# A change to a kernel

A Trainium2 kernel in raw Bass. Each change is traced through the code before it is run; then its result is given, and at the end why.

## The inputs

From the reference program:

~~~python
kernel_name = 'mk_gps_d2_gnn_r16_a771d1'
~~~

The reference program's inputs, by name, type and shape:

~~~text
x: float32 [625, 1024]
src: int32 [20000]
dst: int32 [20000]
edge_type_8: int32 [20000]
L0_gnn_weight: float32 [8, 1024, 1024]
L0_gnn_root: float32 [1024, 1024]
L0_gnn_bias: float32 [1024]
L0_gnn_w_gate: float32 [2048, 1024]
L0_gnn_b_gate: float32 [1024]
L0_mix_Wq: float32 [1024, 1024]
L0_mix_bq: float32 [1024]
L0_mix_Wk: float32 [1024, 1024]
L0_mix_bk: float32 [1024]
L0_mix_Wv: float32 [1024, 1024]
L0_mix_bv: float32 [1024]
L0_mix_Wo: float32 [1024, 1024]
L0_mix_bo: float32 [1024]
L0_ffn_q_nw: float32 [255, 1024]
L0_ffn_q_nb: float32 [255]
L0_ffn_q_w1: float32 [256, 1024, 16]
L0_ffn_q_b1: float32 [256, 16]
L0_ffn_q_w2: float32 [256, 16, 1024]
L0_ffn_q_b2: float32 [256, 1024]
L0_ffn_k_nw: float32 [255, 1024]
L0_ffn_k_nb: float32 [255]
L0_ffn_k_w1: float32 [256, 1024, 16]
L0_ffn_k_b1: float32 [256, 16]
L0_ffn_k_w2: float32 [256, 16, 1024]
L0_ffn_k_b2: float32 [256, 1024]
L0_ffn_v_nw: float32 [255, 1024]
L0_ffn_v_nb: float32 [255]
L0_ffn_v_w1: float32 [256, 1024, 16]
L0_ffn_v_b1: float32 [256, 16]
L0_ffn_v_w2: float32 [256, 16, 1024]
L0_ffn_v_b2: float32 [256, 1024]
L0_ffn_f_nw: float32 [255, 1024]
L0_ffn_f_nb: float32 [255]
L0_ffn_f_w1: float32 [256, 1024, 16]
L0_ffn_f_b1: float32 [256, 16]
L0_ffn_f_w2: float32 [256, 16, 1024]
L0_ffn_f_b2: float32 [256, 1024]
L1_gnn_W: float32 [1024, 1024]
L1_gnn_b: float32 [1024]
L1_mix_Wq: float32 [1024, 1024]
L1_mix_bq: float32 [1024]
L1_mix_Wk: float32 [1024, 1024]
L1_mix_bk: float32 [1024]
L1_mix_Wv: float32 [1024, 1024]
L1_mix_bv: float32 [1024]
L1_mix_Wo: float32 [1024, 1024]
L1_mix_bo: float32 [1024]
L1_ffn_index_b: int32 [128]
L1_ffn_index_t: int32 [128]
L1_ffn_sw1: float32 [512, 1024]
L1_ffn_sb1: float32 [512]
L1_ffn_sw2: float32 [512, 1024]
L1_ffn_sb2: float32 [512]
L1_ffn_sw3: float32 [1024, 512]
L1_ffn_sb3: float32 [1024]
L1_ffn_s_ln_g: float32 [512]
L1_ffn_s_ln_b: float32 [512]
L1_ffn_sg_w: float32 [1, 1024]
L1_ffn_sg_b: float32 [1]
L1_ffn_eg_w: float32 [8, 1024]
L1_ffn_eg_b: float32 [8]
L1_ffn_exp_bias: float32 [8]
L1_ffn_ew1: float32 [8, 512, 1024]
L1_ffn_eb1: float32 [8, 512]
L1_ffn_ew2: float32 [8, 512, 1024]
L1_ffn_eb2: float32 [8, 512]
L1_ffn_ew3: float32 [8, 1024, 512]
L1_ffn_eb3: float32 [8, 1024]
L1_ffn_sel_ln_g: float32 [512]
L1_ffn_sel_ln_b: float32 [512]
~~~

## The kernel

This version passes the check below. Parts that the changes do not touch are left out, as marked.

~~~python
from contextlib import ExitStack
import numpy as np
import concourse.bass as bass
from concourse import mybir
F32 = mybir.dt.float32
BF16 = mybir.dt.bfloat16
F32R = mybir.dt.float32r
I32 = mybir.dt.int32
U32 = mybir.dt.uint32
U16 = mybir.dt.uint16
F16 = mybir.dt.float16
ALU = mybir.AluOpType
ACT = mybir.ActivationFunctionType
AX_X = mybir.AxisListType.X
N = 625
T = 125
NT = N // T
HC = 313
NC2 = 2 * HC
D = 1024
P = 128
KC = D // P
R = 8
# ... lines 24 to 28 left out
LEAVES = 256
LEAF_W = 16
DEPTH = 8
GROUP_LEAVES = P // LEAF_W
GROUPS = LEAVES // GROUP_LEAVES
STEPS = GROUPS + NT - 1
# ... lines 35 to 37 left out
HID = 512
HK = HID // P
RING = 8
# ... lines 41 to 45 left out
COLS = {}
_at = 0
# ... lines 48 to 54 stand in the diff
    _at += _n
NCOLS = _at
# ... lines 57 to 64 stand in the diff
BESIDE = [("q0", m) for m in range(4, 8)] + [("o0", m) for m in range(8)] + [("root", m) for m in range(8)]
def packs_beside(name, m):
    if (name, m) not in BESIDE:
        return range(0)
    at = BESIDE.index((name, m))
    return range(at * PACKS // len(BESIDE), (at + 1) * PACKS // len(BESIDE))
AT, SLOT, JOB = {}, [], {}
def _job(name, i, slot):
    AT[name, i] = len(SLOT)
    JOB.setdefault(name, len(SLOT))
    SLOT.append(slot)
_next = 0
# ... lines 77 to 87 stand in the diff
                     ("coef", 1), ("scat", 8)]):
    for _i in range(_n):
# ... lines 90 to 97 left out
        if (_name, _i) == ("gate_x", 1):
            _job("sums", 0, _next)
# ... lines 100 to 108 stand in the diff
class Count:
    def __init__(self, n=0):
# ... lines 111 to 113 left out
    def next(self, by=1):
        self.n += by
        return self.now()
    def now(self):
        return self.turn + self.n if not isinstance(self.turn, int) else self.n + self.turn
    def before(self, n):
# ... lines 120 to 128 left out
def gps_kernel(nc, x_tok, xT, wts, tree_w, tree_b2, tree_tab, edges, cols, mix_rows, head_rows, tree, ident_in, gate_cols, gate_rows, eb12, eb3,
# ... lines 130 to 132 left out
    with ctx:
# ... lines 134 to 139 left out
        def sem(name):
# ... lines 141 to 147 stand in the diff
        asum = sb("asum", [P, NT, NC2])
        tmp_a = sb("tmp_a", [P, 1024])
        tmp_b = sb("tmp_b", [P, 1024])
        mu = sb("mu", [P, NC2])
        rstd = sb("rstd", [P, NC2])
        ident = sb("ident", [P, P])
        ones = sb("ones", [P, P])
        col = sb("col", [P, NCOLS])
        tree_sb = sb("tree_sb", [P, 2, LEAVES], BF16)
# ... lines 157 to 159 left out
        iota_n = sb("iota_n", [P, NC2])
# ... lines 161 to 163 left out
        def tok(b):
            return big[0:T, b, :].rearrange("p (t d) -> p t d", t=NT)
        X, XN, B2, B3, B4, B5, B6 = (feat(i) for i in range(7))
# ... lines 167 to 207 left out
        def halves(ap):
            return ap.rearrange("p (h c) -> p h c", h=2)
        def pair(j, rows=P):
# ... lines 211 to 213 left out
        product_ready = sem("product_ready")
        psum_free = [sem(f"psum_free{i}") for i in range(PAIRS)]
        operands_ready = sem("operands_ready")
# ... lines 217 to 247 left out
        out_ready = sem("out_ready")
# ... lines 249 to 260 stand in the diff
        xn_back = sem("xn_back")
# ... lines 262 to 284 stand in the diff
        onehot = small[:, 18:26]
# ... lines 286 to 295 left out
        leaf_c = small[0:T, 88:93]
        key_c = small[0:T, 93:98]
        rank_c = small[0:T, 98:103]
        cnt = small[:, 103:105]
        upto = small[:, 105:107]
# ... lines 301 to 306 left out
        mix_rows_sb = [big[0:1, 4, 0:2048], big[0:1, 5, 0:2048]]
        bd = big[:, 6, 3040:3040 + KC * P].rearrange("p (h c) -> p h c", h=KC)
# ... lines 309 to 316 stand in the diff
        moe_x = big[:, 3, 3072:4096].rearrange("p (k m) -> p k m", k=KC)
        hot_tok = big[0:T, 3, 4096:4096 + NT * P].rearrange("p (t m) -> p t m", t=NT)
# ... lines 319 to 333 left out
        def await_taken(eng, n):
            for s in range(PAIRS):
                if uses(n, s):
                    eng.wait_ge(psum_free[s], uses(n, s))
        def await_one(eng, n):
            eng.wait_ge(psum_free[SLOT[n]], uses(n, SLOT[n]) + 1)
# ... lines 340 to 395 left out
        def _(pool):
# ... lines 397 to 418 left out
            pool.dma_start(X, xT).then_inc(x_in, 16)
            await_taken(pool, JOB["ln0_back4"] + 1)
            pool.dma_start(xn_dram, XN).then_inc(xn_spilled, 16)
            pool.wait_ge(xn_rows_spilled, 16)
            await_taken(pool, JOB["kv0"] + KC)
            pool.dma_start(tok(3), xn_rows_dram).then_inc(xn_rows_back, 16)
            await_taken(pool, AT["o0", KC - 1] + 1)
            pool.dma_start(res_dram, X).then_inc(res_spilled, 16)
# ... lines 427 to 431 left out
            def bias_rows(layer):
# ... lines 433 to 489 stand in the diff
            for dst, src in moe_loads:
                pool.dma_start(dst, src).then_inc(rows_in, 16)
        @block.tensor
        def _(pe):
# ... lines 494 to 496 left out
            def mm(o, lhsT, rhs, start, stop, inc=None):
                ins = pe.matmul(o, lhsT, rhs, start=start, stop=stop)
                if inc is not None:
                    ins.then_inc(inc, 1)
                elif held[0]:
                    ins.then_inc(pieces_used, held[0])
                    held[0] = 0
                return ins
            def begin(n=None):
                n = job.n if n is None else n
                if uses(n, SLOT[n]):
                    pe.wait_ge(psum_free[SLOT[n]], job.before(n))
                return ps[SLOT[n]]
            def taken_all():
                await_taken(pe, job.n)
# ... lines 512 to 516 left out
            def feature_major(lhs_rhs, between=()):
                acc = begin(job.n + len(between))
                last = len(lhs_rhs) - 1
                for k, (lhsT, rhs) in enumerate(lhs_rhs):
                    for h in range(2):
                        mm(acc[0:lhsT.free_size(), 512 * h:512 * h + HC], lhsT,
                           rhs[:, HC * h:HC * (h + 1)], k == 0, k == last,
                           product_ready if (k, h) == (last, 1) else None)
                    if k < len(between):
                        count_pack(between[k])
                job.next()
# ... lines 528 to 538 left out
            def weight_block(act, n_out=8, name=None):
                for m in range(n_out):
                    w = next_piece()
                    feature_major([(w[:, P * k:P * (k + 1)], act[:, k, :]) for k in range(KC)],
                                  packs_beside(name, m))
                    held[0] += 1
# ... lines 545 to 585 left out
            def turn_back(b, t):
                acc = begin()
                for k in range(KC):
                    at = 512 * (k // 4) + T * (k % 4)
                    ins = pe.transpose(acc[:, at:at + T], tok(b)[:, t, P * k:P * (k + 1)], ident[0:T, 0:T])
                ins.then_inc(product_ready, 1)
                job.next()
# ... lines 593 to 645 left out
            for r in range(R):
# ... lines 647 to 651 left out
                for m in range(KC):
# ... lines 653 to 657 left out
                    for k in range(KC):
                        for w, part in ((high, 0), (high, 1), (low, 0)):
                            for h in range(2):
                                at = NC2 * k + HC * h
# ... lines 662 to 667 left out
            pe.wait_ge(operands_ready, stage("u"))
# ... lines 669 to 689 stand in the diff
                mm(acc[:, 1:2], tri, cnt[:, 1:2], False, True)
                for lt in range(2):
# ... lines 692 to 708 stand in the diff
                    acc = begin()
# ... lines 710 to 716 left out
                def output(parity, behind):
                    n = job.n - behind
                    pe.wait_ge(psum_free[SLOT[n]], job.before(n) + 1)
# ... lines 720 to 726 left out
                pe.wait_ge(operands_ready, stage(f"plan_{f}"))
# ... lines 728 to 737 left out
                for step in range(LOOPED, STEPS):
                    if step + 1 < STEPS:
# ... lines 740 to 756 stand in the diff
            for t in range(NT):
                await_one(pe, JOB["scores"] + t)
                acc = begin()
                for k in range(NT):
                    at = T * k if k < 4 else 512
                    ins = pe.transpose(acc[0:T, at:at + T], probs[:, t, T * k:T * (k + 1)],
                                       ident[0:T, 0:T])
# ... lines 764 to 780 stand in the diff
            for t in range(NT):
                acc = begin()
                for s in range(NT):
                    at = T * s if s < 4 else 512
                    ins = pe.transpose(acc[0:T, at:at + T], asum[0:T, s, T * t:T * (t + 1)],
                                       ident[0:T, 0:T])
                ins.then_inc(product_ready, 1)
# ... lines 788 to 795 left out
            pe.wait_ge(operands_ready, stage("x_mixed1"))
# ... lines 797 to 881 left out
        def _(act):
# ... lines 883 to 939 left out
            def tree_steps(f):
                func = ACT.Gelu if f == "f" else ACT.Relu
                fi = "qkvf".index(f)
                job = Count(JOB[f"steps_{f}"])
                def hidden(step, parity):
                    g = act.value_load(plan[0:1, fi, 0, bass.ds(step, 1)], min_val=0, max_val=GROUPS - 1)
                    act.wait_ge(product_ready, job.now() + 1)
                    act.activation(hid[:, parity, :], ps[SLOT[job.n]][:, 0:T], func,
                                   bias=col[:, bass.ds(g + COLS[f"{f}_b1"], 1)]).then_inc(from_scalar, 1)
                act.wait_ge(operands_ready, stage(f"plan_{f}"))
                hidden(0, 0)
                job.n += 1
                with act.Fori(0, LOOPED // UNROLL) as i:
                    job.enter(i, 2 * UNROLL)
                    for u in range(UNROLL):
                        hidden(i * UNROLL + (u + 1), (u + 1) % 2)
                        job.n += 2
                job.leave(LOOPED // UNROLL - 1, 2 * UNROLL)
                for step in range(LOOPED + 1, STEPS):
                    hidden(step, step % 2)
                    job.n += 2
# ... lines 961 to 970 stand in the diff
                for t in range(NT + 2):
                    if t < NT:
                        root_of_var(t)
# ... lines 974 to 980 stand in the diff
                act.activation(halves(dst[:, m, :]), halves(out_ready_at(j)[:])[:, :, 0:HC], ACT.Identity,
                               bias=col[:, COLS[bias] + m:COLS[bias] + m + 1]).then_inc(psum_free[SLOT[j]], 1)
            for m in range(KC):
                take_block("gate_x", m, B3, "gate_b")
            await_taken(act, JOB["gate_x"] + KC + 1)
            act.dma_start(gate_dram, B3).then_inc(gate_spilled, 16)
# ... lines 987 to 1009 left out
            for r in range(R):
# ... lines 1011 to 1018 left out
                else:
                    act.wait_ge(counts_done, 1)
                    act.dma_start(B4, res_dram).then_inc(res_back, 16)
                    act.dma_start(B6, xn_dram).then_inc(xn_back, 16)
# ... lines 1023 to 1025 left out
            for k in range(KC):
                act.wait_ge(to_scalar, told.next())
# ... lines 1028 to 1038 stand in the diff
            act.activation(dis, dis, ACT.Sqrt).then_inc(from_scalar, 1)
            mix_tokens(1)
# ... lines 1041 to 1044 left out
            for c in range(HK):
                j = JOB["shared"] + 2 * c
                act.wait_ge(product_ready, j + 1)
                if c >= 2:
                    out_taken(j - 3)
                act.activation(halves((tmp_a, tmp_b)[c % 2][:, 0:NC2]), pair(j), ACT.Silu,
                               bias=col[:, COLS["sb1"] + c:COLS["sb1"] + c + 1]).then_inc(psum_free[SLOT[j]], 1)
# ... lines 1052 to 1070 left out
        def _(v):
            job = Count()
            heard = Count()
            def product(rows=P):
                v.wait_ge(product_ready, job.now() + 1)
                p = pair(job.n, rows)
                job.next()
                return p
            def wide(rows=P):
                v.wait_ge(product_ready, job.now() + 1)
                p = ps[SLOT[job.n]][0:rows, :]
                job.next()
                return p
            def freed():
                return psum_free[SLOT[job.n - 1]]
            def scalar_done():
                v.wait_ge(from_scalar, heard.next())
            def bias(name, k=0):
                return col[:, COLS[name] + k:COLS[name] + k + 1]
# ... lines 1090 to 1190 left out
            def mix_query(layer, m):
                p = product()
                scalar_done()
                at = KC * (2 * layer + 1) + m
                v.scalar_tensor_tensor(halves(B2[:, m, :]), p, shifted[:, at:at + 1],
                                       halves(buffer(m)[:, 0:NC2]), ALU.add, ALU.max).then_inc(freed(), 1)
            def mix_apply(layer):
# ... lines 1198 to 1200 left out
                v.reciprocal(mu[0:HEADS, :], mu[0:HEADS, :]).then_inc(operands_ready, 1)
                for hp in range(KC):
                    v.wait_ge(psum_free[SLOT[job.n]], uses(job.n, SLOT[job.n]) + 1)
# ... lines 1204 to 1234 stand in the diff
                turn = turns[:, 0:GROUPS]
# ... lines 1236 to 1242 stand in the diff
                for k in range(NT - 1):
                    v.scalar_tensor_tensor(spare[k % 2], ends, float(T * (k + 1)), so_far, ALU.is_ge,
# ... lines 1245 to 1254 left out
                v.tensor_tensor(tile, iota_n[0:1, 0:STEPS], group, ALU.subtract)
# ... lines 1256 to 1270 stand in the diff
                def hidden(g, tile, parity):
                    scalar_done()
                    v.scalar_tensor_tensor(hid[:, 2 + parity, :], leaf_sorted[f][:, bass.ds(tile * T, T)],
                                           col[:, bass.ds(g + COLS["row_leaf"], 1)], hid[:, parity, :],
# ... lines 1275 to 1284 stand in the diff
                    heard.enter(i, UNROLL)
                    tile = load(1, i * UNROLL)
                    for u in range(UNROLL):
                        step = i * UNROLL + (u + 1)
                        after = load(1, step)
                        hidden(load(0, step), after, (u + 1) % 2)
                        output(tile)
                        v.drain()
                        tile = after
                job.leave(LOOPED // UNROLL - 1, 2 * UNROLL)
                heard.leave(LOOPED // UNROLL - 1, UNROLL)
                for step in range(LOOPED, STEPS):
                    if step + 1 < STEPS:
# ... lines 1298 to 1312 stand in the diff
            v.tensor_copy(edge_f, edge_i)
# ... lines 1314 to 1479 left out
            for m in range(KC):
# ... lines 1481 to 1485 left out
                v.tensor_tensor(X[:, m, :], B5[:, m, :], B4[:, m, :], ALU.add)
# ... lines 1487 to 1513 stand in the diff
                v.tensor_copy(probs[:, t, HC:N], s[:, 1, 0:N - HC])
# ... lines 1515 to 1520 left out
                v.reciprocal(row_sum[:, t:t + 1], row_sum[:, t:t + 1])
# ... lines 1522 to 1527 stand in the diff
                              p[:, 0:4 * T].rearrange("p (k c) -> p k c", k=4))
                v.tensor_copy(probsT[:, 4, T * t:T * (t + 1)], p[:, 512:512 + T]).then_inc(freed(), 1)
            for m in range(KC):
                add_product(XN, m)
            v.drain()
# ... lines 1533 to 1550 stand in the diff
            norm("ln2", 2)
            v.tensor_reduce(dis, asum[0:T, :, 0:N], AX_X, ALU.add)
# ... lines 1553 to 1563 left out
            ins.then_inc(operands_ready, 1)
# ... lines 1565 to 1727 left out
            v.engine_nop().then_inc(out_ready, 1)
# ... lines 1729 to 1736 left out
def columns(vec):
    return vec.reshape(-1, P).T
def tree_pieces(w1, w2):
    first = by_output(w1.transpose(1, 0, 2).reshape(D, LEAVES * LEAF_W))
    return interleave(first, by_row(w2.reshape(LEAVES * LEAF_W, D)))
def tree_tables():
# ... lines 1743 to 1750 stand in the diff
    return out
def tree_matrix():
    m = np.zeros((LEAVES, LEAVES), np.float32)
    for leaf in range(LEAVES):
        node = 0
        for level in range(DEPTH):
            right = leaf >> (DEPTH - 1 - level) & 1
            m[node, leaf] = 1.0 if right else -1.0
            node = 2 * node + 1 + right
    return m
def kernel(**a):
# ... lines 1762 to 1792 left out
    tables = {k: columns(v) for k, v in parts.items()}
    for f in "qkvf":
        tables[f"{f}_nb"] = columns(padded(a[f"L0_ffn_{f}_nb"]))
# ... lines 1796 to 1801 stand in the diff
    n_edges = a["src"].shape[0]
# ... lines 1803 to 1827 left out
    first = 8 + 8 * R + 16 + 32 + 6
# ... lines 1829 to 1833 left out
~~~

## The check

Each version is built for the chip and then run in the instruction-level simulator with its race detector on. The run must end, and the outputs must be finite and agree with the reference within bounds. A version can fail by a data race, a semaphore race, a deadlock, NaN or inf, wrong values, a read of memory that it has not written, or a refusal by the build. The simulator fills memory that was never written with NaN and refuses most reads of bytes that still belong to an earlier tile. The race detector takes semaphore waits and drains, with what follows from them, as order. Queue order serves between TensorE's matmuls and transposes, except in the row-tile case below; on another engine it does not order a compute instruction's write after an earlier compute instruction's read, whatever the distance. It also counts as data races, when nothing orders them, two engines on one PSUM bank and 32-partition quadrant, reads included; two matmuls from different row tiles of one tiling mode into one bank and quadrant; and two Pool instructions in which different Q7 cores both read or both write the same 16 partitions, the cores being counted from each operand's start partition. A wait on an engine's compute instruction covers its earlier compute instructions. Most reads of SBUF or PSUM bytes last written under another tensor's name are refused, padding included.

## Change 1, to the kernel above

~~~diff
--- before.py
+++ after.py
@@ -48,7 +48,7 @@
 for _name, _n in [("gnn0_b", 8), ("gate_b", 8), ("mix0_bq", 8), ("mix0_bo", 8),
                   ("q_nb", 2), ("k_nb", 2), ("v_nb", 2), ("f_nb", 2),
                   ("q_b1", GROUPS), ("k_b1", GROUPS), ("v_b1", GROUPS), ("f_b1", GROUPS),
-                  ("row_leaf", GROUPS),
+                  ("row_leaf", GROUPS), ("rights", 2),
                   ("gnn1_b", 8), ("mix1_bq", 8), ("mix1_bo", 8),
                   ("sb1", 4), ("sb2", 4), ("sb3", 8), ("ln_g", 4), ("ln_b", 4)]:
     COLS[_name] = _at
@@ -57,8 +57,12 @@
 def norm_jobs(name):
     order = ["in0", "in1", "in2", "back0", "in3", "back1", "in4", "back2", "back3", "back4"]
     return [(f"{name}_{k}", 1) for k in order]
-def route_jobs(f):
-    return [(f"nodes_{f}", 2), (f"leaves_{f}", 2), (f"order_{f}", 4)]
+def nodes_job(f):
+    return [(f"nodes_{f}", 2)]
+def leaf_jobs(f):
+    return [(f"leaves_{f}", 2), (f"key_{f}", 1), (f"leafc_{f}", 1), (f"upto_{f}", 1)]
+def order_jobs(f):
+    return [(f"order_{f}", 1), (f"sorted_{f}", 1)]
 def mix_jobs(layer):
     return [(f"k{layer}", 5), (f"v{layer}", 5), (f"kv{layer}", 8), (f"q{layer}", 8), (f"norm{layer}", 1),
             (f"apply{layer}", 16), (f"o{layer}", 8)]
@@ -77,11 +81,13 @@
 for _name, _n in ([(f"ln0_back{_t}", 1) for _t in range(NT)] + [("gate_x", 8)] + mix_jobs(0) + [("root", 8)]
                   + [(f"{k}{r}", n) for r in range(R) for k, n in (("cnt", 1), ("agg", 8), ("rel", 8))]
                   + [("gate", 8)]
-                  + norm_jobs("ln1") + route_jobs("q") + route_jobs("k") + route_jobs("v")
-                  + [("sort_q", 8), ("steps_q", 2 * STEPS), ("sort_k", 8), ("steps_k", 2 * STEPS),
-                     ("turn_q", 8), ("sort_v", 8), ("steps_v", 2 * STEPS), ("turn_k", 8)]
-                  + [("scores", 5), ("probsT", 5), ("att", 8), ("tokB", 5)] + route_jobs("f")
-                  + [("sort_f", 8), ("steps_f", 2 * STEPS), ("turn_f", 8)]
+                  + norm_jobs("ln1") + nodes_job("q") + nodes_job("k") + leaf_jobs("q") + nodes_job("v") + order_jobs("q")
+                  + leaf_jobs("k") + leaf_jobs("v") + order_jobs("k") + order_jobs("v")
+                  + [("sort_q", NT), ("steps_q", 2 * STEPS), ("sort_k", NT), ("steps_k", 2 * STEPS),
+                     ("turn_q", NT), ("sort_v", NT), ("steps_v", 2 * STEPS), ("turn_k", NT)]
+                  + [("scores", 5), ("probsT", 5), ("att", 8), ("tokB", 5)]
+                  + nodes_job("f") + leaf_jobs("f") + order_jobs("f")
+                  + [("sort_f", NT), ("steps_f", 2 * STEPS), ("turn_f", NT)]
                   + norm_jobs("ln2") + [("adjT", 5), ("rowsum", 1), ("agg_l1", 8), ("gcn", 8)] + mix_jobs(1)
                   + norm_jobs("ln3") + [("shared", 8), ("lns", 2), ("so", 8), ("gather", 1),
                      ("moe_sel", 1), ("onehotT", 1), ("eb3", 1), ("exp", 4 * EXPERTS), ("hit", 1),
@@ -100,9 +106,9 @@
             _next = (_next + 1) % PAIRS
 def uses(n, slot):
     return SLOT[:n].count(slot)
-ROUTE_STAGES = ("cnt", "pos", "cmp", "plan")
-STAGES = (["norm0", "u", "x_mixed"] + [f"{k}_{f}" for f in "qkv" for k in ROUTE_STAGES]
-          + ["post_q", "post_k", "y"] + [f"{k}_f" for k in ROUTE_STAGES] + ["post_f", "x_ffn0", "adj", "norm1m", "x_mixed1", "sh", "gather", "onehot"]
+STAGES = (["norm0", "u", "x_mixed", "perm_q", "passed_q", "plan_q", "found_q"]
+          + [f"{k}_{f}" for f in "kv" for k in ("perm", "passed", "plan")] + ["found_k", "found_v"]
+          + ["y", "y_rows"] + [f"{k}_f" for k in ("perm", "passed", "plan", "found")] + ["x_ffn0", "adj", "norm1m", "x_mixed1", "sh", "gather", "onehot"]
           + [f"z{e}" for e in range(EXPERTS)] + ["scatter"])
 def stage(name):
     return STAGES.index(name) + 1
@@ -141,7 +147,7 @@
             return ctx.enter_context(nc.semaphore(name))
         x_dram, res_dram, xn_dram = (nc.dram_tensor(n, (P, KC, NC2), F32).ap()
                                      for n in ("x_spill", "residual_spill", "xn_spill"))
-        in_dram = {f: nc.dram_tensor(f"sorted_in_{f}", (N, D), F32).ap() for f in "qkvf"}
+        rows_dram = {k: nc.dram_tensor(f"rows_{k}", (N, D), F32).ap() for k in ("xn", "y")}
         out_dram = {f: nc.dram_tensor(f"sorted_out_{f}", (N, D), F32).ap() for f in "qkvf"}
         big = sb("big", [P, 7, 5120])
         ring = [sb(f"ring{i}", [P, 1024]) for i in range(RING)]
@@ -249,12 +255,11 @@
         out_done = sem("out_done")
         tables_in = sem("tables_in")
         x_spilled = sem("x_spilled")
-        scattered = sem("scattered")
-        sorted_in = sem("sorted_in")
-        out_stored = sem("out_stored")
-        rows_back = [sem(f"rows_back{t}") for t in range(NT)]
-        b2_in = [sem(f"b2_in{u}") for u in range(2)]
-        b2_used = sem("b2_used")
+        rows_stored = {k: sem(f"rows_stored_{k}") for k in ("xn", "y")}
+        sorted_in = {f: sem(f"sorted_in_{f}") for f in "qkvf"}
+        b2_in = {f: sem(f"b2_in_{f}") for f in "qkvf"}
+        out_stored = {f: sem(f"out_stored_{f}") for f in "qkvf"}
+        rows_back = {f: sem(f"rows_back_{f}") for f in "qkvf"}
         x_back = sem("x_back")
         gate_back = sem("gate_back")
         res_back = sem("res_back")
@@ -262,23 +267,28 @@
         shared = sb("hid_plan_heads", [P, 1024])
         hid = shared[:, 0:4 * T].rearrange("p (a t) -> p a t", a=4)
         plan = shared[0:1, 512:512 + 8 * STEPS].bitcast(I32).rearrange("p (f a s) -> p f a s", f=4, a=2)
+        order_i = shared[:, 808:828].bitcast(I32).rearrange("p (f t) -> p f t", f=4)
         head_of = shared[0:HEADS, :]
         rank_i = sb("rank_i", [P, 4, NT], I32)
         leaf_i = sb("leaf_i", [P, 4, NT], I32)
-        route = big[:, 5, :]
-        mask = route[:, 0:2 * NC2].rearrange("p (a n) -> p a n", a=2)
-        signs = route[:, 1280:1280 + NC2].bitcast(BF16).rearrange("p (a n) -> p a n", a=2)
-        key_row = route[:, 2048:2048 + NC2]
-        passed = route[:, 2800:2800 + NC2].bitcast(BF16).rearrange("p (a n) -> p a n", a=2)
-        meet = route[0:1, 3500:3500 + STEPS * (GROUPS - 1)].rearrange("p (i g) -> p i g", i=STEPS)
+        route = {f: big[:, 4 if f == "k" else 5, :] for f in "qkvf"}
+        mask = {f: route[f][:, 0:NC2].bitcast(BF16).rearrange("p (a n) -> p a n", a=2) for f in "qkvf"}
+        signs = {f: route[f][:, 640:640 + NC2].bitcast(BF16).rearrange("p (a n) -> p a n", a=2) for f in "qkvf"}
+        passed = {f: route[f][:, 1280:1280 + NC2].bitcast(BF16).rearrange("p (a n) -> p a n", a=2) for f in "qkvf"}
+        key_row = {f: route[f][:, 1920:1920 + NC2] for f in "qkvf"}
+        perm = {f: route[f][0:T, 2560:2560 + NT * HC].bitcast(BF16).rearrange("p (t n) -> p t n", t=NT)
+                for f in "qkvf"}
+        id_cols = {f: route[f][0:T, 4200:4208].bitcast(BF16)[:, 0:3 * NT].rearrange("p (t c) -> p t c", t=NT)
+                   for f in "qkvf"}
+        meet = big[0:1, 6, 0:STEPS * (GROUPS - 1)].rearrange("p (i g) -> p i g", i=STEPS)
         tab = big[:, 6, 1280:1280 + 512]
         tri = tab[:, 0:P]
-        leaf_wide = tab[:, P:3 * P].rearrange("p (a c) -> p a c", a=2)
+        leaf_wide = tab[:, P:2 * P].bitcast(BF16).rearrange("p (a c) -> p a c", a=2)
         below = tab[:, 3 * P:3 * P + 2 * GROUPS].rearrange("p (a g) -> p a g", a=2)
         ones_bf = tab[:, 448:512].bitcast(BF16)
-        leaf_sorted = {"q": big[:, 6, 0:NC2], "k": big[:, 6, 640:640 + NC2], "v": mu[:], "f": mu[:]}
-        out_tok = {"q": tok(5), "k": tok(0), "v": tok(5), "f": tok(5)}
-        out_flat = {"q": big[0:T, 5, :], "k": big[0:T, 0, :], "v": big[0:T, 5, :], "f": big[0:T, 5, :]}
+        leaf_sorted = {"q": mu[:], "k": rstd[:], "v": tmp_a[:, 0:NC2], "f": mu[:]}
+        out_slot = {"q": 0, "k": 2, "v": 5, "f": 2}
+        back_slot = {"q": 0, "k": 2, "v": 0, "f": 3}
         token_id = small[:, 0:NT]
         dis = small[0:T, 5:5 + NT]
         leaf_less = small[:, 10:18]
@@ -309,8 +319,8 @@
         key_sum = big[:, 6, 4064:4064 + KC * HEADS].rearrange("p (h c) -> p h c", h=KC)
         head_sums = big[:, 6, 3040:4192]
         k_tok, v_tok = (tok(2), tok(3)), (tok(3), tok(4))
-        probs = big[0:T, 5, 0:NT * NC2].rearrange("p (t n) -> p t n", t=NT)
-        probsT = big[0:T, 4, 0:NT * NC2].rearrange("p (t n) -> p t n", t=NT)
+        probs = big[0:T, 4, 0:NT * NC2].rearrange("p (t n) -> p t n", t=NT)
+        probsT = big[0:T, 2, 0:NT * NC2].rearrange("p (t n) -> p t n", t=NT)
         adjT = big[0:T, 3, 0:NT * NC2].rearrange("p (t n) -> p t n", t=NT)
         sh = big[:, 3, 0:HK * NC2].rearrange("p (k n) -> p k n", k=HK)
         sh_sq = big[:, 5, 0:HK * NC2].rearrange("p (k n) -> p k n", k=HK)
@@ -433,57 +443,67 @@
                 pool.wait_ge(rows_free, layer + 1)
                 pool.dma_start(mix_rows_sb[layer], mix_rows[layer:layer + 1, :]).then_inc(rows_in, 16)
                 pool.dma_start(head_of, head_rows).then_inc(rows_in, 16)
-            def scatter(f):
+            def rows_out(k, b):
+                pool.dma_start(rows_dram[k].rearrange("(t p) d -> p t d", p=T), tok(b)
+                               ).then_inc(rows_stored[k], 16)
+            def gather_sorted(f):
                 fi = "qkvf".index(f)
-                pool.wait_ge(operands_ready, stage(f"pos_{f}"))
                 for t in range(NT):
                     pool.indirect_dma_start(
-                        in_dram[f], bass.IndirectOffsetOnAxis(ap=rank_i[0:T, fi, t:t + 1].bitcast(U32), axis=0),
-                        tok(2)[:, t, 0:D], None).then_inc(scattered, 16)
-                pool.wait_ge(scattered, 16 * NT * (fi + 1))
-            def load_sorted(f):
-                pool.dma_start(tok(3)[:, :, 0:D], in_dram[f].rearrange("(t p) d -> p t d", p=T)
-                               ).then_inc(sorted_in, 16)
+                        tok(3)[:, t, :], None, rows_dram["y" if f == "f" else "xn"],
+                        bass.IndirectOffsetOnAxis(ap=order_i[0:T, fi, t:t + 1].bitcast(U32), axis=0)
+                    ).then_inc(sorted_in[f], 16)
+            def gather_b2(f):
+                fi = "qkvf".index(f)
+                for t in range(NT):
+                    pool.indirect_dma_start(
+                        tok(out_slot[f])[:, t, :], None, tree_b2[fi],
+                        bass.IndirectOffsetOnAxis(ap=leaf_i[0:T, fi, t:t + 1].bitcast(U32), axis=0)
+                    ).then_inc(b2_in[f], 16)
             def rows_to_tokens(f):
                 fi = "qkvf".index(f)
-                await_taken(pool, JOB[f"steps_{f}"] + 2 * STEPS)
-                pool.dma_start(out_dram[f].rearrange("(t p) d -> p t d", p=T), out_tok[f]
-                               ).then_inc(out_stored, 16)
-                pool.wait_ge(out_stored, 16 * (fi + 1))
-                if f in "kv":
-                    before = "turn_q" if f == "k" else "turn_k"
-                    await_taken(pool, JOB[before] + 8)
+                for t in range(NT):
+                    await_one(pool, JOB[f"steps_{f}"] + min(2 * (GROUPS + t), 2 * STEPS - 1))
+                    pool.dma_start(out_dram[f][T * t:T * (t + 1), :], tok(out_slot[f])[:, t, :]
+                                   ).then_inc(out_stored[f], 16)
+                pool.wait_ge(out_stored[f], 16 * NT)
                 for t in range(NT):
                     pool.indirect_dma_start(
-                        tok(2)[:, t, 0:D], None, out_dram[f],
+                        tok(back_slot[f])[:, t, :], None, out_dram[f],
                         bass.IndirectOffsetOnAxis(ap=rank_i[0:T, fi, t:t + 1].bitcast(U32), axis=0)
-                    ).then_inc(rows_back[t], 16)
-                    at = fi * NT + t
-                    if at >= 2:
-                        pool.wait_ge(b2_used, at - 1)
-                    pool.indirect_dma_start(
-                        (tmp_a, tmp_b)[at % 2][0:T, :], None, tree_b2[fi],
-                        bass.IndirectOffsetOnAxis(ap=leaf_i[0:T, fi, t:t + 1].bitcast(U32), axis=0)
-                    ).then_inc(b2_in[at % 2], 16)
+                    ).then_inc(rows_back[f], 16)
             pool.wait_ge(operands_ready, stage("x_mixed"))
             pool.dma_start(x_dram, X).then_inc(x_spilled, 16)
             pool.dma_start(tab, tree_tab).then_inc(tables_in, 16)
-            scatter("q")
-            load_sorted("q")
-            scatter("k")
-            scatter("v")
-            await_taken(pool, JOB["sort_q"] + 8)
-            load_sorted("k")
+            await_taken(pool, JOB["ln1_back4"] + 1)
+            rows_out("xn", 2)
+            pool.wait_ge(operands_ready, stage("found_q"))
+            pool.wait_ge(rows_stored["xn"], 16)
+            gather_sorted("q")
+            pool.wait_ge(x_spilled, 16)
+            gather_b2("q")
+            pool.wait_ge(operands_ready, stage("found_k"))
+            gather_b2("k")
+            pool.wait_ge(operands_ready, stage("found_v"))
+            gather_b2("v")
+            await_taken(pool, JOB["sort_q"] + NT)
+            gather_sorted("k")
             rows_to_tokens("q")
-            await_taken(pool, JOB["sort_k"] + 8)
-            load_sorted("v")
+            await_taken(pool, JOB["sort_k"] + NT)
+            gather_sorted("v")
             rows_to_tokens("k")
+            await_taken(pool, JOB["turn_q"] + NT)
+            rows_to_tokens("v")
+            await_taken(pool, JOB["att"] + 8)
             pool.dma_start(X, x_dram).then_inc(x_back, 16)
-            rows_to_tokens("v")
-            pool.wait_ge(operands_ready, stage("y"))
             pool.dma_start(tab, tree_tab).then_inc(tables_in, 16)
-            scatter("f")
-            load_sorted("f")
+            pool.wait_ge(operands_ready, stage("y_rows"))
+            rows_out("y", 2)
+            pool.wait_ge(rows_stored["y"], 16)
+            pool.wait_ge(operands_ready, stage("found_f"))
+            gather_sorted("f")
+            gather_b2("f")
+            await_taken(pool, JOB["sort_f"] + NT)
             rows_to_tokens("f")
             bias_rows(1)
             pool.wait_ge(rows_free, 3)
@@ -669,21 +689,21 @@
             weight_block(B2)
             pe.wait_ge(operands_ready, stage("x_mixed"))
             norm("ln1", 2)
-            def route_ffn(f):
-                weight_block(XN, 2)
-                taken_all()
+            def route_leaves(f):
+                for nt in range(2):
+                    await_one(pe, JOB[f"nodes_{f}"] + nt)
                 for lt in range(2):
-                    feature_major([(tree_sb[:, nt, P * lt:P * (lt + 1)], signs[:, nt, :])
+                    feature_major([(tree_sb[:, nt, P * lt:P * (lt + 1)], signs[f][:, nt, :])
                                    for nt in range(2)])
-                taken_all()
-                feature_major([(leaf_wide[:, lt, :], mask[:, lt, :]) for lt in range(2)])
+                for lt in range(2):
+                    await_one(pe, JOB[f"leaves_{f}"] + lt)
+                feature_major([(leaf_wide[:, lt, :], mask[f][:, lt, :]) for lt in range(2)])
                 acc = begin()
                 for t in range(NT):
                     for lt in range(2):
-                        mm(acc[0:T, t:t + 1], mask[:, lt, T * t:T * (t + 1)], leaf_wide[:, lt, 0:1],
+                        mm(acc[0:T, t:t + 1], mask[f][:, lt, T * t:T * (t + 1)], leaf_wide[:, lt, 0:1],
                            lt == 0, lt == 1, product_ready if (t, lt) == (NT - 1, 1) else None)
                 job.next()
-                pe.wait_ge(operands_ready, stage(f"cnt_{f}"))
                 acc = begin()
                 mm(acc[:, 0:1], tri, cnt[:, 0:1], True, True)
                 mm(acc[:, 1:2], ones[:], cnt[:, 0:1], True, False)
@@ -692,17 +712,19 @@
                     mm(acc[0:1, 512:512 + GROUPS], cnt[:, lt:lt + 1], below[:, lt, :], lt == 0, lt == 1,
                        product_ready if lt else None)
                 job.next()
-                pe.wait_ge(operands_ready, stage(f"cmp_{f}"))
-                feature_major([(ones_bf, passed[:, lt, :]) for lt in range(2)])
+            def route_order(f):
+                pe.wait_ge(operands_ready, stage(f"perm_{f}"))
+                acc = begin()
+                for s in range(NT):
+                    for t in range(NT):
+                        mm(acc[0:T, 3 * s:3 * s + 3], perm[f][:, t, T * s:T * (s + 1)], id_cols[f][:, t, :],
+                           t == 0, t == NT - 1, product_ready if (s, t) == (NT - 1, NT - 1) else None)
+                job.next()
+                pe.wait_ge(operands_ready, stage(f"passed_{f}"))
+                feature_major([(ones_bf, passed[f][:, lt, :]) for lt in range(2)])
             def turn_rows(b):
-                for m in range(KC):
-                    acc = begin()
-                    for t in range(NT):
-                        at = T * t if t < 4 else 512
-                        ins = pe.transpose(acc[:, at:at + T], tok(b)[:, t, P * m:P * (m + 1)],
-                                           ident[0:T, 0:T])
-                    ins.then_inc(product_ready, 1)
-                    job.next()
+                for t in range(NT):
+                    turn_back(b, t)
             def tree_steps(f):
                 fi = "qkvf".index(f)
                 def hidden(step):
@@ -740,17 +762,24 @@
                         hidden(step + 1)
                     output(step % 2, 2)
             pe.wait_ge(tables_in, 16)
+            weight_block(XN, 2)
+            weight_block(XN, 2)
+            route_leaves("q")
+            weight_block(XN, 2)
+            route_order("q")
+            route_leaves("k")
+            route_leaves("v")
+            route_order("k")
+            route_order("v")
             for f in "qkv":
-                route_ffn(f)
-            for f in "qkv":
-                pe.wait_ge(sorted_in, 16 * ("qkv".index(f) + 1))
+                if f == "v":
+                    pe.wait_ge(rows_back["q"], 16 * NT)
+                    turn_rows(back_slot["q"])
+                pe.wait_ge(sorted_in[f], 16 * NT)
                 turn_rows(3)
                 tree_steps(f)
-                if f == "k":
-                    pe.wait_ge(operands_ready, stage("post_q"))
-                    turn_rows(2)
-            pe.wait_ge(operands_ready, stage("post_k"))
-            turn_rows(2)
+            pe.wait_ge(rows_back["k"], 16 * NT)
+            turn_rows(back_slot["k"])
             taken_all()
             for t in range(NT):
                 feature_major([(B6[:, k, T * t:T * (t + 1)], B3[:, k, :]) for k in range(KC)])
@@ -764,17 +793,20 @@
                 ins.then_inc(product_ready, 1)
                 job.next()
             taken_all()
+            pe.wait_ge(rows_back["v"], 16 * NT)
             for m in range(KC):
-                feature_major([(tok(2)[:, t, P * m:P * (m + 1)], probsT[:, t, :]) for t in range(NT)])
+                feature_major([(tok(0)[:, t, P * m:P * (m + 1)], probsT[:, t, :]) for t in range(NT)])
             pe.wait_ge(operands_ready, stage("y"))
             to_token_major(XN)
             pe.wait_ge(tables_in, 32)
-            route_ffn("f")
-            pe.wait_ge(sorted_in, 64)
+            weight_block(XN, 2)
+            route_leaves("f")
+            route_order("f")
+            pe.wait_ge(sorted_in["f"], 16 * NT)
             turn_rows(3)
             tree_steps("f")
-            pe.wait_ge(operands_ready, stage("post_f"))
-            turn_rows(2)
+            pe.wait_ge(rows_back["f"], 16 * NT)
+            turn_rows(back_slot["f"])
             pe.wait_ge(operands_ready, stage("x_ffn0"))
             norm("ln2", 2)
             pe.wait_ge(operands_ready, stage("adj"))
@@ -961,10 +993,9 @@
             def root_of_var(t, of=ln_scale):
                 act.wait_ge(to_scalar, told.next())
                 act.activation(of[t % 2], of[t % 2], ACT.Sqrt).then_inc(from_scalar, 1)
-            def take_back(name, t):
-                j = JOB[f"{name}_back{t}"]
+            def take_turned(j, dst, t):
                 p = out_ready_at(j)
-                act.activation(XN[:, :, T * t:T * (t + 1)].rearrange("p (h k) n -> p h k n", h=2),
+                act.activation(dst[:, :, T * t:T * (t + 1)].rearrange("p (h k) n -> p h k n", h=2),
                                halves(p[:])[:, :, 0:4 * T].rearrange("p h (k n) -> p h k n", k=4),
                                ACT.Copy).then_inc(psum_free[SLOT[j]], 1)
             def norm(name, twice=False):
@@ -974,7 +1005,7 @@
                         if twice:
                             root_of_var(t)
                     if t >= 2:
-                        take_back(name, t - 2)
+                        take_turned(JOB[f"{name}_back{t - 2}"], XN, t - 2)
             norm("ln0")
             def take_block(name, m, dst, bias):
                 j = AT[name, m]
@@ -1028,11 +1059,20 @@
                 act.activation(B3[:, k, :], B2[:, k, :], ACT.Tanh).then_inc(from_scalar, 1)
             norm("ln1", twice=True)
             for f in "qkv":
+                if f == "v":
+                    for t in range(NT):
+                        take_turned(JOB["turn_q"] + t, B6, t)
+                for t in range(NT):
+                    take_turned(JOB[f"sort_{f}"] + t, B4, t)
                 tree_steps(f)
+            for t in range(NT):
+                take_turned(JOB["turn_k"] + t, B3, t)
             for t in range(NT):
                 act.wait_ge(to_scalar, told.next())
                 act.activation(probs[:, t, 0:N], probs[:, t, 0:N], ACT.Exp, bias=row_max[:, t:t + 1],
                                scale=D ** -0.5, accum_out=row_sum[:, t:t + 1]).then_inc(from_scalar, 1)
+            for t in range(NT):
+                take_turned(JOB["sort_f"] + t, B4, t)
             tree_steps("f")
             norm("ln2")
             act.wait_ge(to_scalar, told.next())
@@ -1204,31 +1244,37 @@
                     job.next()
                     v.tensor_tensor(halves(B2[:, hp, :]), product(), halves(buffer(hp)[:, 0:NC2]),
                                     ALU.mult).then_inc(freed(), 1)
-            def route_ffn(f):
+            def route_signs(f):
+                assert job.n == JOB[f"nodes_{f}"]
+                v.tensor_scalar(halves(signs[f][:, 0, :]), product(), bias(f"{f}_nb", 0), 0.0, ALU.add,
+                                ALU.is_gt)
+                first = freed()
+                v.tensor_scalar(halves(signs[f][:, 1, :]), product(), bias(f"{f}_nb", 1), 0.0, ALU.add,
+                                ALU.is_gt)
+                v.drain()
+                v.memset(signs[f][:, :, N:NC2], 0.5).then_inc(freed(), 1)
+                v.engine_nop().then_inc(first, 1)
+            def route_leaves(f):
                 fi = "qkvf".index(f)
-                for nt in range(2):
-                    v.tensor_scalar(halves(tmp_a[:, 0:NC2]), product(), bias(f"{f}_nb", nt), 0.0,
-                                    ALU.add, ALU.is_gt)
-                    v.drain()
-                    v.tensor_scalar(signs[:, nt, :], tmp_a[:, 0:NC2], 2.0, -1.0, ALU.mult,
-                                    ALU.add).then_inc(freed(), 1)
-                    v.drain()
                 for lt in range(2):
-                    v.tensor_scalar(halves(mask[:, lt, :]), product(), float(DEPTH), None,
-                                    ALU.is_equal).then_inc(freed(), 1)
-                v.drain()
-                v.tensor_reduce(cnt, mask[:, :, 0:N], AX_X, ALU.add).then_inc(operands_ready, 1)
-                v.scalar_tensor_tensor(halves(key_row), product(), 1024.0, halves(iota_n[:]), ALU.mult,
+                    v.tensor_scalar(halves(mask[f][:, lt, :]), product(), bias("rights", lt), 0.0,
+                                    ALU.is_equal, ALU.add,
+                                    accum_out=cnt[:, lt:lt + 1]).then_inc(freed(), 1)
+                v.scalar_tensor_tensor(halves(key_row[f]), product(), 1024.0, halves(iota_n[:]), ALU.mult,
                                        ALU.add).then_inc(freed(), 1)
+                v.tensor_copy(id_cols[f][:, :, 0], token_id[0:T, 0:1].broadcast_to([T, NT]))
+                v.tensor_copy(id_cols[f][:, :, 1], iota_n[0:T, 0:NT])
                 v.tensor_copy(leaf_c, wide(T)[:, 0:NT]).then_inc(freed(), 1)
                 v.drain()
+                v.tensor_copy(id_cols[f][:, :, 2], leaf_c)
                 v.scalar_tensor_tensor(key_c, leaf_c, 1024.0, token_id[0:T, :], ALU.mult, ALU.add)
-                v.tensor_copy(leaf_i[0:T, fi, :], leaf_c)
                 v.drain()
                 for t in range(NT):
-                    v.tensor_scalar(tmp_b[0:T, 0:N], key_row[0:T, 0:N], key_c[:, t:t + 1], 0.0,
+                    v.tensor_scalar(perm[f][:, t, 0:N], key_row[f][0:T, 0:N], key_c[:, t:t + 1], 0.0,
                                     ALU.is_lt, ALU.add, accum_out=rank_c[:, t:t + 1])
-                    v.drain()
+                v.drain()
+                for t in range(NT):
+                    v.tensor_scalar(perm[f][:, t, :], iota_n[0:T, :], rank_c[:, t:t + 1], None, ALU.is_equal)
                 v.tensor_copy(rank_i[0:T, fi, :], rank_c).then_inc(operands_ready, 1)
                 p = wide()
                 v.tensor_copy(upto, p[:, 0:2])
@@ -1236,7 +1282,7 @@
                 v.tensor_copy(turn, p[0:1, 512:512 + GROUPS]).then_inc(freed(), 1)
                 v.drain()
                 for lt in range(2):
-                    ins = v.tensor_scalar(passed[:, lt, :], iota_n[:], upto[:, lt:lt + 1], None, ALU.is_ge)
+                    ins = v.tensor_scalar(passed[f][:, lt, :], iota_n[:], upto[:, lt:lt + 1], None, ALU.is_ge)
                 ins.then_inc(operands_ready, 1)
                 ends, spare = turn, [turns[:, GROUPS:2 * GROUPS], turns[:, 2 * GROUPS:3 * GROUPS]]
                 so_far = iota_n[0:1, 0:GROUPS]
@@ -1256,15 +1302,22 @@
                 v.drain()
                 v.tensor_copy(plan[:, fi, :, :], turns[:, 0:2 * STEPS].rearrange(
                     "p (a i) -> p a i", a=2)).then_inc(operands_ready, 1)
+            def route_order(f):
+                fi = "qkvf".index(f)
+                assert job.n == JOB[f"order_{f}"]
+                found = wide(T)[:, 0:3 * NT].rearrange("p (t c) -> p t c", t=NT)
+                v.tensor_copy(leaf_i[0:T, fi, :], found[:, :, 2])
+                v.tensor_copy(key_c, found[:, :, 0])
+                v.drain()
+                v.scalar_tensor_tensor(key_c, found[:, :, 1], float(T), key_c, ALU.mult,
+                                       ALU.add).then_inc(freed(), 1)
+                v.drain()
+                v.tensor_copy(order_i[0:T, fi, :], key_c).then_inc(operands_ready, 1)
                 v.tensor_copy(halves(leaf_sorted[f]), product()).then_inc(freed(), 1)
                 v.drain()
-            def take_turned(dst):
-                for m in range(KC):
-                    p = wide()
-                    v.tensor_copy(dst[:, m, 0:4 * T], p[:, 0:4 * T])
-                    v.tensor_copy(dst[:, m, 4 * T:N], p[:, 512:512 + T]).then_inc(freed(), 1)
             def tree_steps(f):
                 fi = "qkvf".index(f)
+                out_rows = big[0:T, out_slot[f], :]
                 def load(which, step):
                     return v.value_load(plan[0:1, fi, which, bass.ds(step, 1)], min_val=0,
                                         max_val=(GROUPS, NT)[which] - 1)
@@ -1275,10 +1328,10 @@
                                            ALU.is_equal, ALU.mult).then_inc(psum_free[SLOT[job.n]], 1)
                     job.next()
                 def output(tile):
-                    acc = out_flat[f][:, bass.ds(tile * D, D)]
+                    acc = out_rows[:, bass.ds(tile * D, D)]
                     v.tensor_tensor(acc, wide(T), acc, ALU.add).then_inc(freed(), 1)
-                v.memset(out_flat[f], 0.0)
-                v.drain()
+                assert job.n == JOB[f"steps_{f}"]
+                v.wait_ge(b2_in[f], 16 * NT)
                 hidden(load(0, 0), load(1, 0), 0)
                 with v.Fori(0, LOOPED // UNROLL) as i:
                     job.enter(i, 2 * UNROLL)
@@ -1298,15 +1351,6 @@
                         hidden(load(0, step + 1), load(1, step + 1), (step + 1) % 2)
                     output(load(1, step))
                     v.drain()
-            def add_b2(f):
-                fi = "qkvf".index(f)
-                for t in range(NT):
-                    at = fi * NT + t
-                    v.wait_ge(rows_back[t], 16 * (fi + 1))
-                    v.wait_ge(b2_in[at % 2], 16 * (at // 2 + 1))
-                    row = tok(2)[:, t, 0:D]
-                    v.tensor_tensor(row, row, (tmp_a, tmp_b)[at % 2][0:T, :], ALU.add).then_inc(b2_used, 1)
-                v.drain()
             v.memset(ones[:], 1.0).then_inc(ones_ready, 1)
             v.memset(no_record, -1.0).then_inc(blank_ready, 1)
             v.wait_ge(edges_in, 32)
@@ -1487,27 +1531,25 @@
             v.drain()
             v.engine_nop().then_inc(operands_ready, 1)
             norm("ln1", 2, twice=True)
-            for f in "qkv":
-                route_ffn(f)
-            take_turned(B4)
+            route_signs("q")
+            route_signs("k")
+            route_leaves("q")
+            route_signs("v")
+            route_order("q")
+            route_leaves("k")
+            route_leaves("v")
+            route_order("k")
+            route_order("v")
+            job.next(NT)
             tree_steps("q")
-            take_turned(B4)
-            v.wait_ge(x_spilled, 16)
+            job.next(NT)
             tree_steps("k")
-            add_b2("q")
-            v.engine_nop().then_inc(operands_ready, 1)
-            take_turned(B6)
-            take_turned(B4)
-            v.wait_ge(out_stored, 16)
+            job.next(2 * NT)
             tree_steps("v")
-            add_b2("k")
-            v.engine_nop().then_inc(operands_ready, 1)
+            v.wait_ge(product_ready, JOB["turn_k"] + 1)
             v.memset(B3[:, :, N:NC2], 0.0)
-            v.drain()
-            take_turned(B3)
-            add_b2("v")
-            v.wait_ge(out_stored, 48)
-            v.memset(big[0:T, 4, :], 0.0)
+            job.next(NT)
+            assert job.n == JOB["scores"]
             for t in range(NT):
                 s = product(T)
                 v.tensor_copy(probs[:, t, 0:HC], s[:, 0, :])
@@ -1522,6 +1564,7 @@
                 v.drain()
                 v.tensor_scalar(probs[:, t, 0:N], probs[:, t, 0:N], row_sum[:, t:t + 1], None,
                                 ALU.mult).then_inc(freed(), 1)
+            v.memset(probsT[:, :, N:NC2], 0.0)
             for t in range(NT):
                 p = wide(T)
                 v.tensor_copy(probsT[:, 0:4, T * t:T * (t + 1)],
@@ -1533,18 +1576,18 @@
             v.engine_nop().then_inc(operands_ready, 1)
             take_token_major(2)
             v.drain()
-            route_ffn("f")
-            take_turned(B4)
-            tree_steps("f")
+            v.engine_nop().then_inc(operands_ready, 1)
+            route_signs("f")
+            route_leaves("f")
+            route_order("f")
             v.wait_ge(x_back, 16)
             for k in range(KC):
                 v.tensor_tensor(X[:, k, :], X[:, k, :], XN[:, k, :], ALU.add)
-            add_b2("f")
-            v.engine_nop().then_inc(operands_ready, 1)
-            for k in range(KC):
-                p = wide()
-                v.tensor_tensor(X[:, k, 0:4 * T], p[:, 0:4 * T], X[:, k, 0:4 * T], ALU.add)
-                v.tensor_tensor(X[:, k, 4 * T:N], p[:, 512:512 + T], X[:, k, 4 * T:N],
+            job.next(NT)
+            tree_steps("f")
+            for t in range(NT):
+                rows = X[:, :, T * t:T * (t + 1)].rearrange("p (h k) n -> p h k n", h=2)
+                v.tensor_tensor(rows, halves(wide())[:, :, 0:4 * T].rearrange("p h (k n) -> p h k n", k=4), rows,
                                 ALU.add).then_inc(freed(), 1)
             v.drain()
             v.engine_nop().then_inc(operands_ready, 1)
@@ -1743,8 +1786,11 @@
     leaf = np.arange(P)
     out = np.zeros((P, 512), np.float32)
     out[:, 0:P] = leaf[:, None] <= leaf[None, :]
+    wide = out[:, P:2 * P].copy().view(np.uint16)
     for lt in range(2):
-        out[:, P * (lt + 1):P * (lt + 2)] = (leaf + P * lt)[:, None]
+        wide[:, P * lt:P * (lt + 1)] = ((leaf + P * lt).astype(np.float32).view(np.uint32) >> 16)[:, None]
+    out[:, P:2 * P] = wide.view(np.float32)
+    for lt in range(2):
         out[:, 3 * P + GROUPS * lt:3 * P + GROUPS * (lt + 1)] = (
             (leaf + P * lt)[:, None] < GROUP_LEAVES * (np.arange(GROUPS) + 1))
     out.view(np.uint32)[:, 448:512] = 0x3F803F80
@@ -1796,6 +1842,7 @@
         tables[f"{f}_b1"] = columns(a[f"L0_ffn_{f}_b1"].reshape(-1))
     tables["row_leaf"] = (np.arange(P)[:, None] // LEAF_W
                           + GROUP_LEAVES * np.arange(GROUPS)[None, :]).astype(np.float32)
+    tables["rights"] = columns((tree_matrix() > 0).sum(0).astype(np.float32))
     cols = np.concatenate([tables[n] for n in COLS], 1)
     xT = np.concatenate([a["x"].T, np.zeros((D, NC2 - N), a["x"].dtype)], 1)
     xT = xT.reshape(KC, P, NC2).transpose(1, 0, 2)
~~~

### Trace

1. Hunks in diff order.
 - Column table gains `("rights", 2)`; job lists are split into nodes, leaf and order jobs; `sort_*`/`turn_*` shrink from 8 to NT=5.
 - STAGES: q has perm, passed, plan, found; then k and v perm/passed/plan; then `found_k`, `found_v`.
 - `in_dram` becomes `rows_dram`; one semaphore per f for `sorted_in`, `b2_in`, `out_stored`, `rows_back`.
 - SBUF: `order_i` in `hid_plan_heads`; `route` in slot 4 for k and slot 5 for q, v, f; `out_slot` q 0, k 2, v 5, f 2; `back_slot` 0, 2, 0, 3; `probs` in slot 4, `probsT` in slot 2.
 - Pool: sorted gathers by `order_i`, b2 gathered straight into the output slots, stores per tile.
 - PE: `route_leaves`, `route_order`, token-major turns.
 - Scalar: evacuates the turns, except `turn_f`.
 - Vector: 0/1 signs, `rights` compare, permutation matrix, `wait_ge(b2_in[f], 80)` in place of the memset.
 - Host: `leaf_wide` packed as bf16, `rights` table.

2. Do the route pieces fit one slot? In fp32 words: mask 0..626, signs 640..1266, passed 1280..1906, key_row 1920..2546, perm 2560..4125 (5*313), id_cols 4200..4208. None overlap and all lie below 5120. `plan` ends at 512+8*36=800, and `order_i` takes 808..828. No collision.

3. Does the 0/1 sign arithmetic hold? The matrix is +1 for right and -1 for left. With signs of 0/1, a matching leaf gives its number of rights and any other gives less. The pad of 0.5 gives (2r-8)/2 = r-4, never r, so the pad column drops out of `cnt`. The values are small integers, exact in bf16; ids 0..124, tile 0..4 and leaf 0..255 are exact too. The arithmetic stands.

4. Are the stage numbers issued in list order? Vector runs signs q, signs k, leaves q (perm, passed, plan), signs v, order q (found_q), leaves k, leaves v, order k, order v. That is the order of STAGES. The jobs follow the same order: nodes q, nodes k, leaf jobs q, nodes v, order q, and so on. PE issues the same sequence. The numbers match.

5. Can `signs["v"]` overwrite `signs["q"]` in slot 5 while PE reads it? Vector's signs v comes after the products of leaf, key, leafc and upto of q, all later on PE than the reads of signs q. `passed["v"]` is written after Vector took `sorted_q`, so PE's read of `passed["q"]` is finished. Both are closed by `product()`.

6. Do the order matmuls disturb one another in PSUM? Five groups share a bank, each with start at t==0. By the Trainium skill's PSUM page a first matmul clears bits, not data, and each group is complete before the next starts. This is safe.

7. Per-tile stores: tile t's last group is at most 31, so its last step is at most 31+t, whose output job is 2(31+t)+2 = 2(GROUPS+t): 64, 66, 68, 70, then 72 cut to 71. Output of step 35 is job 71, as no hidden follows it. `await_one` waits for that job's release, which rides on the accumulate. The stores read final rows.

8. `gather_b2("q")` writes tok(0), the slot of X. Pool first has `pool.wait_ge(x_spilled, 16)`, and found_q lies after ln1. `gather_b2("k")` writes tok(2). `rows_out("xn", 2)` read it, with `rows_stored["xn"]` awaited, and the ln1 turns were taken by `await_taken(pool, JOB["ln1_back4"] + 1)`. Both targets are free.

9. `gather_b2("v")` writes tok(5), which is big[0:125, 5, 0:5120]. Slot 5 is also the route area of v. Who still reads it? Pool's only new guard is `pool.wait_ge(operands_ready, stage("found_v"))`. Vector raises found_v in `route_order`: `v.tensor_copy(order_i[0:T, fi, :], key_c).then_inc(operands_ready, 1)`. The product awaited before that is `order_v`. Only on the next line does Vector wait for `sorted_v`: `v.tensor_copy(halves(leaf_sorted[f]), product())`.

10. On PE, `route_order` issues the `order_v` matmuls with `product_ready`, then `pe.wait_ge(operands_ready, stage(f"passed_{f}"))`, and then `feature_major([(ones_bf, passed[f][:, lt, :]) for lt in range(2)])`. For f="v" this reads big[:, 5, 1280:1906]: four matmuls, two halves for each lt, all after the increment that starts the chain to Pool. Tile t=1 of the b2 gather writes columns 1024..2047 of the same slot on partitions 0..124. The bytes overlap.

11. Could another wait order the two? From `rows_out("xn", 2)` up to the found_v wait Pool waits on found_q, rows_stored, x_spilled and found_k; neither these nor its earlier waits depend on `sorted_v`. Between found_k and found_v Pool issues only `gather_b2("k")`. The next wait that would cover PE's read is `await_taken(pool, JOB["sort_q"] + NT)`, placed after the gather. PE's `begin` waits for PSUM slots and says nothing to Pool. `perm["v"]` and `id_cols["v"]` are covered by the order product; `passed["v"]` is not. Nothing orders the DMA write after PE's read.

12. Is the same pattern met for the others? For q the gather goes to slot 0 and the route is in slot 5; for k slots 2 and 4; for f slots 2 and 5. Only v shares.

13. Remaining places. `take_turned(JOB["sort_q"] + t, B4, t)` writes slot 4 over route k after a product that follows PE's reads of `passed["k"]`; PE's wait for passed_k covers Vector's earlier use. The v rows come back into tok(0) after `await_taken(pool, JOB["turn_q"] + NT)`. `probsT` in slot 2 is written after score products that follow turn_k. Each is ordered.

14. Weighing: shapes, counts and arithmetic hold, and no cycle of waits shows in the printed lines. The one fault is the b2 gather for v, released by found_v, against PE's `sorted_v` read of `passed["v"]` in slot 5. It does not depend on timing for a detector that works on waits. The forecast is a data race reported there, ahead of any wrong value.

Verdict before the run: it fails with a data race (chance of passing: 7 in 100).

### Result

The version failed with a data race.

~~~text
RaceCondition: Single-core race (core 0)
WRITE(big) without proper synchronization with prior op READ(big) which is PE instruction #5595, but this WRITE is only synchronized with PE instructions through #5594. The current op is SDMA packets on SWDGE queue 0 (qPoolDynamic) engines 5,6,7,8,9 (#188 on engine 0).
Prior Instruction I-9006 :  PE Matmult wait:S[psum_free0]>=69 out=[dt.float32@pair0_set:[[1024, 128], [1, 313]]] in=[dt.bfloat16@big_set+53760:[[71680, 128], [1, 313]], dt.bfloat16@big_set+64896:[[71680, 128], [1, 128]]] start_tensor_calc=True stop_tensor_calc=False tile_size=(128, 128) tile_position=(0, 0) 
Current Instruction I-2421 :  PL DMACopy out=[dt.float32@big_set+26624:[[35840, 125], [1, 1024]]] in=[dt.float32@in_b2_v_set:[[1024, 256], [1, 1024]], dt.uint32@leaf_i_set+11:[[20, 125], [1, 1]], R[Pool_last_index_2419]] queue=qPoolDynamic mode=Copy oob_is_err=True cce_op=AluOpType.bypass single_packet=False ant_dge_precooked=False  update:S[b2_in_v]+=16
~~~

## Trying a fix

Steps 9 to 11 found this fault: I-2421 is the tile 1 gather from `in_b2_v`, and PE #5595, one past the covered #5594, starts the `passed["v"]` reads (53760 bytes is column 13440 = 2·5120 + ... in a 71680-element row, namely slot 5). Pool needs a wait on `sorted_v`'s release. The same kind of slip stands at `v.memset(B3[:, :, N:NC2], 0.0)`: no increment that PE awaits follows it before the `scores` reads.

~~~diff
--- before.py
+++ after.py
@@ -486,4 +486,5 @@
             gather_b2("k")
             pool.wait_ge(operands_ready, stage("found_v"))
+            await_taken(pool, JOB["sorted_v"] + 1)
             gather_b2("v")
             await_taken(pool, JOB["sort_q"] + NT)
@@ -1546,7 +1547,7 @@
             tree_steps("k")
             job.next(2 * NT)
+            v.wait_ge(product_ready, JOB["steps_v"])
+            v.memset(B3[:, :, N:NC2], 0.0)
             tree_steps("v")
-            v.wait_ge(product_ready, JOB["turn_k"] + 1)
-            v.memset(B3[:, :, N:NC2], 0.0)
             job.next(NT)
             assert job.n == JOB["scores"]
~~~

Vector releases `sorted_v` only after its last matmul, so the new Pool wait covers every read of `passed["v"]`; nothing on that path needs the v gather, so no cycle arises. The memset now follows the `sort_v` transposes, the last readers of tok(3), and precedes the `steps_v` releases that PE's `taken_all` awaits before `scores`. The main risk is a further ordering fault behind left-out lines. Chance of passing: 77 in 100.

The patched version passed the check.

The pass confirms the Pool wait; no chip ran the patched version. It cures the reported race, giving up overlap of the v gather with `sorted_v`. The memset hunk was not tested alone. The cause's "53760 bytes is column 13440 = 2·5120 + ..." is false: the offset counts bf16 elements, so it is word 26880 = 5·5120 + 1280. The kept `found_v` wait is now redundant, because Vector's `sorted_v` release follows that increment.

## Why change 1 failed

The check's rule decides: only waits, drains and what follows from them order a DMA write after a PE read. `found_v` covers the `order_v` product, not the later `sorted_v` one. Before the change the b2 rows went to `tmp_a` and `tmp_b`, so no b2 gather touched the route slot.

The Trainium skill's architecture page calls unsynchronised access to the same memory a real hazard. A chip could therefore sum overwritten bits.

The memset falls under a second rule. A wait on the increment of an engine's compute instruction covers that engine's earlier compute instructions and what they had waited for, but nothing else of another engine's. PE's `taken_all()` hears Scalar's releases of `turn_k` and Vector's releases of `steps_v`. With the memset ahead of `tree_steps("v")`, the latter cover it.

The trace in hindsight. Steps 9 to 11 decided the reported race and hold.

Step 14 is false in "The one fault is the b2 gather for v". In the failing version Vector's `v.memset(B3[:, :, N:NC2], 0.0)` waits for `JOB["turn_k"] + 1` and is followed by no increment that PE awaits before its score matmuls read `B3[:, k, :]`, pad included. Before the change, Vector's own `take_turned(B3)` released PSUM after the memset, which ordered it. Step 13 did not examine this memset.

The run stopped at the first race, so no message showed the second; it rests on the printed lines alone, and the patched version closes both.

To carry over. When a DMA is retargeted into a buffer that shares scratch with another engine's operands, check that its wait covers the last read of each scratch piece, not just the product that supplies the DMA's indices. When an evacuation moves to another engine, check what its old releases also ordered.
